# A change to a kernel

A Trainium2 kernel in raw Bass. Each change is traced through the code before it is run; then its result is given, and at the end why.

## The inputs

From the reference program:

~~~python
kernel_name = 'mk_conv_preact_d2_conv_nhwc64_r2_232b6f'
~~~

The reference program's inputs, by name, type and shape:

~~~text
x: float32 [8, 128, 128, 32]
L0_conv_w15: float32 [5, 5, 96, 32]
L0_conv_b15: float32 [32]
L0_conv_w25: float32 [5, 5, 32, 32]
L0_conv_b25: float32 [32]
L0_conv_w13: float32 [3, 3, 96, 32]
L0_conv_b13: float32 [32]
L0_conv_w23: float32 [3, 3, 32, 32]
L0_conv_b23: float32 [32]
L0_conv_w12: float32 [2, 2, 96, 32]
L0_conv_b12: float32 [32]
L0_conv_w22: float32 [2, 2, 32, 32]
L0_conv_b22: float32 [32]
L0_conv_wd1: float32 [3, 3, 32, 32]
L0_conv_bd1: float32 [32]
L0_conv_wd2: float32 [3, 3, 32, 32]
L0_conv_bd2: float32 [32]
L0_conv_wd3: float32 [3, 3, 32, 32]
L0_conv_bd3: float32 [32]
L0_conv_wca: float32 [1, 1, 32, 96]
L0_conv_bca: float32 [96]
L0_conv_wcb: float32 [3, 3, 128, 32]
L0_conv_bcb: float32 [32]
L0_conv_bn_gamma: float32 [32]
L0_conv_bn_beta: float32 [32]
L0_conv_bn_mean: float32 [32]
L0_conv_bn_var: float32 [32]
L0_conv_whf: float32 [1, 1, 96, 32]
L0_conv_bhf: float32 [32]
L1_conv_codebook: float32 [512, 32]
~~~

## The kernel

This version passes the check below. Parts that the changes do not touch are left out, as marked.

~~~python
import numpy as np
import concourse.bass as bass
from concourse import mybir
from concourse.alu_op_type import AluOpType as ALU
from contextlib import ExitStack
ACT = mybir.ActivationFunctionType
F32 = mybir.dt.float32
F32R = mybir.dt.float32r
U32 = mybir.dt.uint32
P = 128
IMAGES, HEIGHT, WIDTH, CH = 8, 128, 128, 32
CODES = 512
ROWS = HEIGHT // 2
COLS = WIDTH // 2
BLK = 4
JN = COLS // BLK
PAD = 2
RP = ROWS + 2 * PAD
HALF = JN // 2
# ... lines 20 to 28 stand in the diff
KST = PARTS * CH + 2
LEAK = 0.3
PRIMED = 1
GN_EPS, BN_EPS = 1e-5, 1e-3
LL, HL, LH, HH = range(4)
BANDS = (LH, HL, HH)
CONVS = {
    "w15": (3, (-2, -1, 0, 1, 2), (-2, -1, 0, 1, 2)),
    "w13": (3, (-1, 0, 1), (-1, 0, 1)),
    "w25": (1, (-2, -1, 0, 1, 2), (-2, -1, 0, 1, 2)),
    "w12": (3, (0, 1), (0, 1)),
    "w23": (1, (-1, 0, 1), (-1, 0, 1)),
    "w22": (1, (0, 1), (0, 1)),
    "wd1": (1, (-2, 0, 2), (-2, 0, 2)),
    "wd2": (1, (-2, 0, 2), (-2, 0, 2)),
    "wd3": (1, (-2, 0, 2), (-2, 0, 2)),
    "wca": (3, (0,), (0,)),
# ... lines 46 to 59 stand in the diff
SLOTS, FIRST = weight_slots()
NW = FIRST["end"]
ORDER = ["w15", "w13", "w25", "w12", "w23", "w22", "wd1", "wd2", "wd3"]
GROUP = {}
# ... lines 64 to 66 left out
for _m in range(3):
    for _h in range(2):
        GROUP["wca", _m, _h] = len(GROUP)
for _n in ("whf", "wcb"):
    for _h in range(2):
        GROUP[_n, _h] = len(GROUP)
NG = len(GROUP)
RING = 4
assert NG % RING == 0
COL = {n: i for i, n in enumerate(["b15", "b13", "b12", "b25", "b23", "b22", "bd1", "bd2", "bd3", "bca0", "bca1",
                                   "bca2", "bcb", "bn_gamma", "bn_beta", "bn_mean", "bn_var", "bhf"])}
# ... lines 78 to 122 stand in the diff
MAKER = {"w25": "w15", "w23": "w13", "w22": "w12", "wd2": "wd1", "wd3": "wd2", "wca": "wd3"}
LEAKY = ORDER
HAS_EDGE = ["w15", "w13", "w12", "wd1", "wd2"]
def last_products():
    seen = {}
    for i, x in enumerate(PLAN):
        if x[0] == "mm":
            key = ("wca", x[3], x[2]) if x[1] == "wca" else (x[1], x[2])
# ... lines 131 to 147 stand in the diff
        def sb(name, shape, dt=F32):
            return ctx.enter_context(nc.sbuf_tensor(name, shape, dt))
        def sem(name):
            return ctx.enter_context(nc.semaphore(name))
# ... lines 152 to 154 left out
        gmean = sb("gmean", [P, P])
# ... lines 156 to 159 left out
        cst = sb("cst", [P, CODES], F32R)
        yh = sb("yh", [P, 2, 2, P], F32R)
        yl = sb("yl", [P, 2, 2, P], F32R)
        yst = sb("yst", [P, 2, BLK, 2, P], F32R)
        xnat = sb("xnat", [P, 2, CW])
        xord = sb("xord", [P, 2, CW])
        xt = sb("xt", [P, 2, 2, 2, 2, ROWS])
        sd = sb("sd", [P, 2, 2, 2, ROWS])
        chigh = xt[:, 0].rearrange("p w j e i -> p (w j e i)").bitcast(F32R)
# ... lines 169 to 175 stand in the diff
        z = sb("z", [P, 2, HALF, ROWS])
        wtmp = z[:, :].rearrange("p e (j s) i -> p e j s i", s=2)
        ync = sb("ync", [P, 2, CW])
        vqc = sb("vqc", [P, 2, CW])
        idx = sb("idx", [P, 2, 16, 8], U32)
        top8 = sb("top8", [P, 4, 8])
        st1 = sb("st1", [P, XCHUNKS, 6])
        st2 = sb("st2", [P, XCHUNKS, 6])
# ... lines 184 to 189 left out
        scale1 = sb("scale1", [P, 1])
        shift1 = sb("shift1", [P, 1])
# ... lines 192 to 202 left out
        ring = [ctx.enter_context(nc.psum_tensor(f"ring{i}", [P, HALF, ROWS], F32)) for i in range(RING)]
        score = [ctx.enter_context(nc.psum_tensor(f"score{i}", [P, CODES], F32)) for i in range(4)]
        s_w = {n: sem(f"s_w_{n}") for n in CONVS}
# ... lines 206 to 209 left out
        s_xT = sem("s_xT")
        s_xord = sem("s_xord")
        s_xev = sem("s_xev")
        s_dwt = sem("s_dwt")
        s_agg = [sem(f"s_agg{i}") for i in range(2)]
        s_mean = [sem(f"s_mean{i}") for i in range(2)]
        s_dev = [sem(f"s_dev{i}") for i in range(2)]
        s_var = [sem(f"s_var{i}") for i in range(2)]
        s_veps = [sem(f"s_veps{i}") for i in range(2)]
# ... lines 219 to 224 stand in the diff
        s_leaky = sem("s_leaky")
# ... lines 226 to 232 stand in the diff
        s_cbs = sem("s_cbs")
        s_bias = sem("s_bias")
        s_parts = sem("s_parts")
        s_yh = sem("s_yh")
# ... lines 237 to 239 left out
        s_idx = sem("s_idx")
        s_yT = sem("s_yT")
        s_yev = sem("s_yev")
# ... lines 243 to 252 left out
        LEAKY_TILE = {"w15": ha, "w13": hb, "w12": ha, "wd1": ha, "wd2": hb, "wd3": ha}
# ... lines 254 to 263 left out
        def own(tile, half, rows=slice(PAD, PAD + ROWS)):
            return tile[:, half * HALF:(half + 1) * HALF, rows]
        def raw(par, slot):
            return bands[par][:, slot // 2, :, slot % 2, :]
        @block.sync
        def _(sp):
            def load(b, k):
                wait(sp, s_xord, XCHUNKS * b + k - 1)
                for e in range(2):
                    sp.dma_start(xnat[e * ROWS:(e + 1) * ROWS, k % 2, :],
                                 xv[b, e, :, k * CW:(k + 1) * CW] if isinstance(b, int) else
                                 xv[bass.ds(b, 1), e, :, k * CW:(k + 1) * CW].rearrange("b i n -> (b i) n")
                                 ).then_inc(s_x[k % 2], 16)
            def store(v, c):
                sp.wait_ge(s_add, PRIMED + XCHUNKS * v + c + 1)
                for e in range(2):
                    sp.dma_start(ov[v, e, :, c * CW:(c + 1) * CW] if isinstance(v, int) else
                                 ov[bass.ds(v, 1), e, :, c * CW:(c + 1) * CW].rearrange("b i n -> (b i) n"),
                                 vqc[e * ROWS:(e + 1) * ROWS, c % 2, :]).then_inc(s_store[c % 2], 16)
            for dst, src in ((idn, ident), (gmean, group_mean), (prm, params), (cb4, codes4), (pmask, part_mask)):
                sp.dma_start(dst[:, :], src[:, :]).then_inc(s_const, 16)
            for k in range(XCHUNKS):
                load(0, k)
            def stack(v, j):
                if j >= 2:
                    wait_apart(sp, s_tile, TILES * v + JTILES * (j - 1), s_passed[2])
                sp.wait_ge(s_yl, JN * v + j + 1)
                for k, part in enumerate((yh, yl, yh)):
                    for g in range(BLK):
# ... lines 293 to 312 stand in the diff
        @block.tensor
        def _(pe):
            def transpose4(dst, src, last):
# ... lines 316 to 336 stand in the diff
            def bias2(v):
                pe.wait_ge(s_neg, v + 1)
                pe.wait_ge(s_cbs, v + 1)
                nc.tensor.matmul(score[2][:, :], factors[:, :], cbs[:, :], start=True, stop=True)\
# ... lines 341 to 378 stand in the diff
                    elif half == 0:
                        pe.wait_ge(s_edge, len(HAS_EDGE) * b + HAS_EDGE.index(MAKER[n]) + 1)
                elif n == "wd1":
                    if kind == 0:
                        pe.wait_ge(s_sum, 2 * b + half + 1)
# ... lines 384 to 396 stand in the diff
                key = ("wca", m, half) if n == "wca" else (n, half)
                first, last = SPAN[key]
                g = GROUP[key]
                if i == first:
                    wait(pe, s_free, NG * b + g - (RING - 1))
                if (n, half, m, kind) not in seen:
                    seen.add((n, half, m, kind))
# ... lines 404 to 413 stand in the diff
                elif i in MAP_DONE:
                    t.then_inc(s_cbmap, 1)
            def body(b, par, conv, quant, nxt):
                seen, v = set(), b - 1
                for i, step in enumerate(PLAN):
                    what = step[0]
# ... lines 420 to 444 stand in the diff
        @block.scalar
        def _(act):
            for n in CONVS:
                hi = min([f for f in FIRST.values() if f > FIRST[n]])
                act.dma_start(w_sb[:, FIRST[n]:hi, :], weights[:, FIRST[n]:hi, :]).then_inc(s_w[n], 16)
            def col(name):
                return prm[:, COL[name]:COL[name] + 1]
            def edge_copy(tiles):
# ... lines 453 to 458 stand in the diff
                bank = ring[g % RING]
                act.wait_ge(s_grp, NG * b + g + 1)
                if n in LEAKY:
                    wait(act, s_leaky, len(LEAKY) * 2 * b + g - 1)
                    nc.scalar.activation(z[:, g % 2], bank[:, :, :], ACT.Identity, bias=col("b" + n[1:]))\
# ... lines 464 to 482 stand in the diff
                    t.then_inc(s_free, 1)
                else:
                    nc.scalar.activation(br[0][:, half * HALF:(half + 1) * HALF, :], bank[:, :, :],
                                         ACT.Identity, bias=bnbh[:, :], scale=bnsh[:, :])
                    t = nc.scalar.activation(br[1][:, half * HALF:(half + 1) * HALF, :], bank[:, :, :],
                                             ACT.Sigmoid, bias=bnb[:, :], scale=bns[:, :])
                    t.then_inc(s_free, 1)
            def high(v, par, j):
                act.wait_ge(s_agg[1], v + 1)
                if j >= 2:
                    act.wait_ge(s_yst[j % 2], STACKED * ((JN // 2) * v + j // 2))
                nc.scalar.copy(yh[:, j % 2], bands[par][:, :, j].rearrange("p w e i -> p w (e i)"))\
                    .then_inc(s_yh, 1)
            def xorder(b, k):
                act.wait_ge(s_x[k % 2], 32 * ((XCHUNKS // 2) * b + k // 2 + 1))
                wait(act, s_xT, XCHUNKS * b + k - 1)
                src = xnat[:, k % 2, :].rearrange("p (j g w c) -> p w j g c", g=4, w=2, c=CH)
                dst = xord[:, k % 2, :].rearrange("p (w j g c) -> p w j g c", w=2, g=4, c=CH)
# ... lines 501 to 538 stand in the diff
                                             ACT.Identity, bias=0.0, scale=scale1[p, :])
                t.then_inc(s_hfw, 1)
            def body(b, par, conv, quant, nxt):
                v = b - 1
                for i, step in enumerate(PLAN):
                    what = step[0]
                    if nxt and i == 0:
                        for k in range(2):
                            xorder(b + 1, k)
                    if quant and what == "mean2":
                        for j in range(2):
                            high(v, 1 - par, j)
                    elif quant and what == "tile":
                        if step[1] % JTILES == JTILES // 2 and step[1] // JTILES + 2 < JN:
                            high(v, 1 - par, step[1] // JTILES + 2)
# ... lines 554 to 583 stand in the diff
            def after(ins, sem, value):
                ins.then_inc(sem, 1)
                dve.wait_ge(sem, value)
            def statistics(which, n, sem, base):
                dve.wait_ge(s_mean[which], n + 1)
                after(nc.vector.tensor_copy(mall[which][:, :], score[0][:, 0:1]), sem, base + 1)
                after(nc.vector.tensor_tensor(dev[which][:, :], mv[which][:, 0:1], mall[which][:, :],
                                              ALU.subtract), sem, base + 2)
                nc.vector.scalar_tensor_tensor(out=vsum[which][:, :], in0=dev[which][:, :],
                                               scalar=dev[which][:, :], in1=mv[which][:, 1:2], op0=ALU.mult,
                                               op1=ALU.add).then_inc(s_dev[which], 1)
            def variance(which, n):
                dve.wait_ge(s_var[which], n + 1)
                nc.vector.tensor_scalar_add(veps[which][:, :], score[1][:, 0:1], GN_EPS).then_inc(s_veps[which], 1)
                dve.wait_ge(s_rstd[which], n + 1)
            NSTEP = 2 * XCHUNKS + 4
            def xchunk(n, par, k):
                base = NSTEP * n + 2 * k
                dve.wait_ge(s_xev, XCHUNKS * n + k + 1)
                slot = xt[:, k % 2]
                nc.vector.bn_stats(st1[:, k, :], slot.rearrange("p w j e i -> p (w j e i)"))
                wait(dve, s_dwt, XCHUNKS * n + k)
                nc.vector.tensor_tensor(sd[:, 0], slot[:, 0], slot[:, 1], ALU.add).then_inc(s_dn, 1)
                nc.vector.tensor_tensor(sd[:, 1], slot[:, 1], slot[:, 0], ALU.subtract).then_inc(s_dn, 1)
                dve.wait_ge(s_dn, base + 2)
                js = slice(2 * k, 2 * k + 2)
                pair = sd[:, :].rearrange("p s j e i -> p e j s i")
                nc.vector.tensor_tensor(bands[par][:, 0, js], pair[:, 0], pair[:, 1], ALU.add)
                nc.vector.tensor_tensor(bands[par][:, 1, js], pair[:, 1], pair[:, 0], ALU.subtract)\
                    .then_inc(s_dwt, 1)
            def aggregate1(n):
                wait_apart(dve, s_dwt, XCHUNKS * (n + 1), s_passed[0])
                nc.vector.bn_aggr(mv[0][:, :], st1[:, :, :]).then_inc(s_agg[0], 1)
            def mean1(n):
# ... lines 618 to 624 stand in the diff
                dve.wait_ge(s_dn, NSTEP * (n + 1))
                nc.vector.tensor_scalar(shift1[:, :], mall[0][:, :], rstd[0][:, :], -2.0, ALU.mult, ALU.mult)\
                    .then_inc(s_norm, 1)
            def leaky(b, n, half):
                g = GROUP[n, half]
                js = slice(half * HALF, (half + 1) * HALF)
                dst = own(LEAKY_TILE[n][0], half) if n in LEAKY_TILE else br[("w25", "w23", "w22").index(n)][:, js, :]
                dve.wait_ge(s_free, NG * b + g + 1)
                nc.vector.scalar_tensor_tensor(out=dst, in0=z[:, g % 2], scalar=LEAK, in1=z[:, g % 2],
                                               op0=ALU.mult, op1=ALU.max).then_inc(s_leaky, 1)
            def branch_sum(b, half):
                js = slice(half * HALF, (half + 1) * HALF)
                dve.wait_ge(s_leaky, len(LEAKY) * 2 * b + GROUP["w22", half] + 1)
                after(nc.vector.tensor_tensor(br[0][:, js, :], br[0][:, js, :], br[1][:, js, :], ALU.add),
                      s_dc, 2 * b + half + 1)
                nc.vector.tensor_tensor(own(hb[0], half), br[0][:, js, :], br[2][:, js, :], ALU.add)\
                    .then_inc(s_sum, 1)
            QSTEP = 1 + 2 + 4 * 4 + 1 + 2 + 1 + 3
            def finish(v, par):
                bn = bands[par]
                part = wtmp[:, :].rearrange("p e j s i -> p s j e i")
                base = QSTEP * v
# ... lines 647 to 653 stand in the diff
                    .then_inc(s_dq, 1)
                nc.vector.scalar_tensor_tensor(out=raw(par, LH), in0=raw(par, LH), scalar=0.25, in1=br[2][:, :, :],
                                               op0=ALU.mult, op1=ALU.add).then_inc(s_band, 1)
                dve.wait_ge(s_dq, base + 3)
                dve.wait_ge(s_band, v + 1)
                for r in range(4):
                    js = slice(r * JN // 4, (r + 1) * JN // 4)
                    at = base + 4 + 4 * r
# ... lines 662 to 665 left out
                    dve.wait_ge(s_dq, at + 1)
# ... lines 667 to 670 left out
                    dve.wait_ge(s_dq, at + 3)
# ... lines 672 to 685 left out
            def bias2(v):
                base = QSTEP * v + 23
                hh, lo, bb = slice(0, 2 * CH), slice(2 * CH, 3 * CH), slice(3 * CH, KST)
                dve.wait_ge(s_cbs, v + 1)
                nc.vector.tensor_copy(cst[hh, :], cbs[hh, :])
                after(nc.vector.tensor_copy(chigh[lo, :], cbs[lo, :]), s_dq, base + 1)
                nc.vector.tensor_tensor(cst[lo, :], cbs[lo, :], chigh[lo, :], ALU.subtract)
                dve.wait_ge(s_bias, v + 1)
                after(nc.vector.tensor_copy(chigh[bb, :], score[2][bb, :]), s_dq, base + 2)
                after(nc.vector.scalar_tensor_tensor(out=brest[bb, :], in0=chigh[bb, :], scalar=pmask[bb, 0:1],
                                                     in1=score[2][bb, :], op0=ALU.mult, op1=ALU.add),
# ... lines 697 to 710 stand in the diff
            def body(b, par, conv, quant, nxt):
                v = b - 1
                if quant:
                    finish(v, 1 - par)
                for i, step in enumerate(PLAN):
                    what = step[0]
                    if quant and what == "mean2":
                        statistics(1, v, s_dq, QSTEP * v + 20)
                    elif quant and what == "var2":
# ... lines 720 to 749 left out
            def col(name):
                return prm[:, COL[name]:COL[name] + 1]
            nc.vector.tensor_scalar_add(bnv[:, :], col("bn_var"), BN_EPS).then_inc(s_bnv, 1)
# ... lines 753 to 759 left out
            nc.vector.tensor_scalar_mul(bhfh[:, :], col("bhf"), 0.5).then_inc(s_bn, 1)
# ... lines 761 to 767 left out
        def _(pool):
            def rsqrt(dst, src, done):
                nc.gpsimd.tensor_tensor(dst[:, :], src[:, :], power[:, :], ALU.pow).then_inc(done, 1)
            def norm(which, n):
                pool.wait_ge(s_veps[which], n + 1)
                rsqrt(rstd[which], veps[which], s_rstd[which])
            def gather(v, t):
                c, k = t // CTILES, t % CTILES
                if k == 0:
                    pool.wait_ge(s_store[c % 2], PRIMED + 32 * ((XCHUNKS // 2) * v + c // 2))
                wait_apart(pool, s_idx, TILES * v + t + 1, s_passed[1])
# ... lines 779 to 782 left out
            def low(v, par, j):
                pool.wait_ge(s_yh, JN * v + j + 1)
                nc.gpsimd.tensor_tensor(yl[:, j % 2], bands[par][:, :, j].rearrange("p w e i -> p w (e i)"),
                                        yh[:, j % 2], ALU.subtract).then_inc(s_yl, 1)
            def add(v, c):
                pool.wait_ge(s_yev, XCHUNKS * v + c + 1)
                pool.wait_ge(s_gather[c % 2], 256 * ((XCHUNKS // 2) * v + c // 2 + 1))
                nc.gpsimd.tensor_tensor(vqc[:, c % 2, :], vqc[:, c % 2, :], ync[:, c % 2, :], ALU.add)\
                    .then_inc(s_add, 1)
            def attend(b, m):
                for half in range(2):
                    js = slice(half * HALF, (half + 1) * HALF)
                    pool.wait_ge(s_free, NG * b + GROUP["wca", m, half] + 1)
                    nc.gpsimd.tensor_tensor(own(hf[m][0], half), own(hf[m][0], half), br[m][:, js, :], ALU.mult)\
                        .then_inc(s_phf, 1)
            def body(b, par, conv, quant, nxt):
                v = b - 1
                for i, step in enumerate(PLAN):
                    what = step[0]
# ... lines 802 to 806 left out
                    elif quant and what == "tile":
                        t = step[1]
                        if t % JTILES == JTILES // 2 and t // JTILES + 2 < JN:
                            low(v, 1 - par, t // JTILES + 2)
                        gather(v, t)
                        if t % CTILES == 5 and t > CTILES:
                            add(v, t // CTILES - 1)
                    elif nxt and what == "var1":
                        norm(0, b + 1)
                    elif conv and what == "mm":
# ... lines 817 to 830 stand in the diff
            pool.wait_ge(s_zero, 1)
            pool.wait_ge(s_bnv, 1)
            rsqrt(bnr, bnv, s_bnr)
            norm(0, 0)
# ... lines 835 to 855 stand in the diff
    from concourse.bass_utils import run_bass_kernel_spmd
    nc = bacc.Bacc("TRN2", target_bir_lowering=False, num_devices=1)
    a = {k.replace("L0_conv_", ""): np.ascontiguousarray(v) for k, v in inputs.items()}
    weights = np.concatenate([block_matrices(a[n], n) for n in CONVS], axis=1)
    bca = a["bca"].reshape(3, CH)
    a.update(bca0=bca[0], bca1=bca[1], bca2=bca[2])
    params = np.stack([np.tile(a[n], BLK) for n in COL], axis=1)
# ... lines 863 to 881 left out
~~~

## The check

Each version is built for the chip and then run in the instruction-level simulator with its race detector on. The run must end, and the outputs must be finite and agree with the reference within bounds. A version can fail by a data race, a semaphore race, a deadlock, NaN or inf, wrong values, a read of memory that it has not written, or a refusal by the build. The simulator fills memory that was never written with NaN and refuses most reads of bytes that still belong to an earlier tile.

## Change 1, to the kernel above

~~~diff
--- before.py
+++ after.py
@@ -20,9 +20,11 @@
 MAP = JN * ROWS
 XCHUNKS = 8
 CW = WIDTH // XCHUNKS * CH
+SIDE_LL = 3
 TILES = WIDTH
 JTILES = TILES // JN
 CTILES = TILES // XCHUNKS
+XTURN = 12
 BANKS = 4
 PARTS = 3
 STACKED = 16 * PARTS * BLK
@@ -46,14 +48,24 @@
     "wcb": (4, (-1, 0, 1), (-1, 0, 1)),
     "whf": (3, (0,), (0,)),
 }
-ONE_BY_ONE = ("wca", "whf")
+OWN, EDGE, LEFT, RIGHT = range(4)
+KINDS = {"w15": (OWN, EDGE), "w13": (OWN, LEFT, RIGHT), "w25": (OWN, EDGE), "w12": (OWN, RIGHT),
+         "w23": (OWN, EDGE), "w22": (OWN, EDGE), "wd1": (OWN, EDGE), "wd2": (OWN, EDGE), "wd3": (OWN, EDGE),
+         "wca": (OWN,), "wcb": (OWN, LEFT, RIGHT), "whf": (OWN,)}
+PACKED = {"w23": ((-1, False), (0, True)), "w22": ((0, True),)}
+def row_offsets(name, kind):
+    if kind == EDGE and name in PACKED:
+        return [off for off, _ in PACKED[name]]
+    return CONVS[name][1]
+def maps_of(name, kind):
+    return range(CONVS[name][0] if kind in (OWN, EDGE) else 1)
 def weight_slots():
     slots, first = {}, {}
-    for name, (maps, rows, _) in CONVS.items():
+    for name in CONVS:
         first[name] = len(slots)
-        for m in range(maps):
-            for kind in range(1 if name in ONE_BY_ONE else 2):
-                for ky in range(len(rows)):
+        for kind in KINDS[name]:
+            for m in maps_of(name, kind):
+                for ky in range(len(row_offsets(name, kind))):
                     slots[name, m, kind, ky] = len(slots)
     first["end"] = len(slots)
     return slots, first
@@ -78,45 +90,45 @@
 def make_plan():
     plan = []
     for n in ORDER:
-        maps, rows, _ = CONVS[n]
-        for kind in range(2):
+        for kind in KINDS[n]:
             for half in range(2):
-                for m in range(maps):
-                    for ky in range(len(rows)):
+                for m in maps_of(n, kind):
+                    for ky in range(len(row_offsets(n, kind))):
                         plan.append(("mm", n, half, m, kind, ky))
     for m in range(3):
         for half in range(2):
-            plan.append(("mm", "wca", half, m, 0, 0))
-    lead = 34
+            plan.append(("mm", "wca", half, m, OWN, 0))
+    for m in range(4):
+        if m == 3:
+            plan += [("mm", "whf", half, 2, OWN, 0) for half in range(2)]
+        for half in range(2):
+            for ky in range(3):
+                plan.append(("mm", "wcb", half, m, OWN, ky))
+        if m in (1, 2):
+            plan += [("mm", "whf", half, m - 1, OWN, 0) for half in range(2)]
+        plan.append(("cbmap", m))
+    for kind in (LEFT, RIGHT):
+        for half in range(2):
+            for ky in range(3):
+                plan.append(("mm", "wcb", half, 0, kind, ky))
+    lead, rear = 34, 30
     at = {lead: [("mean2",)], lead + 4: [("var2",)], lead + 8: [("bias2",)]}
-    steps = [x for c in range(XCHUNKS)
-             for x in [("ychunk", c)] + [("tile", t) for t in range(c * CTILES, (c + 1) * CTILES)]]
-    places = [i for i in range(lead + 12, len(plan) - 6)
-              if not (plan[i][1] in ("w22", "wd1", "wd2", "wd3") and plan[i][4] == 1)]
+    steps = []
+    for c in range(XCHUNKS):
+        steps.append(("ychunk", c))
+        for t in range(CTILES):
+            if t == XTURN:
+                steps.append(("xchunk", c))
+            steps.append(("tile", c * CTILES + t))
+    places = [i for i in range(lead + 12, len(plan) - rear)
+              if not (plan[i][1] in ("w22", "wd1", "wd2", "wd3") and plan[i][4] != OWN)]
     for k, x in enumerate(steps):
         at.setdefault(places[k * len(places) // len(steps)], []).append(x)
+    at.setdefault(len(plan) - rear, []).append(("mean1",))
+    at.setdefault(len(plan) - rear + 4, []).append(("var1",))
     out = []
     for i, x in enumerate(plan):
         out += at.get(i, [])
-        out.append(x)
-    cb = []
-    for m in range(4):
-        if m == 3:
-            cb += [("mm", "whf", half, 2, 0, 0) for half in range(2)]
-        for kind in range(2):
-            for half in range(2):
-                for ky in range(3):
-                    cb.append(("mm", "wcb", half, m, kind, ky))
-        if m in (1, 2):
-            cb += [("mm", "whf", half, m - 1, 0, 0) for half in range(2)]
-        cb.append(("cbmap", m))
-    for i, x in enumerate(cb):
-        if i % 2 == 0 and i // 2 < XCHUNKS:
-            out.append(("xchunk", i // 2))
-        if i == 26:
-            out.append(("mean1",))
-        if i == 30:
-            out.append(("var1",))
         out.append(x)
     return out
 PLAN = make_plan()
@@ -131,17 +143,29 @@
             seen.setdefault(key, []).append(i)
     return {k: (v[0], v[-1]) for k, v in seen.items()}
 SPAN = last_products()
-MAP_DONE = [max(j for j in range(i) if PLAN[j][0] == "mm") for i, x in enumerate(PLAN) if x[0] == "cbmap"][:3]
+MAP_DONE = [max(j for j in range(i) if PLAN[j][0] == "mm") for i, x in enumerate(PLAN) if x[0] == "cbmap"]
 EDGES = ((slice(0, P // 2), slice(1, JN), slice(0, JN - 1)),
          (slice(P // 2, P), slice(0, JN - 1), slice(1, JN)))
+SIDES = ((0, slice(P - CH, P), slice(0, JN - 1), slice(1, JN)),
+         (1, slice(0, CH), slice(1, JN), slice(0, JN - 1)))
 def wait(eng, sem, value):
     if not isinstance(value, int) or value > 0:
         eng.wait_ge(sem, value)
 def wait_apart(eng, sem, value, passed):
     wait(eng, sem, value)
     eng.sem_inc(passed, 1)
-def unit(c, t=None):
-    return (CTILES + 1) * c + (0 if t is None else 1 + t)
+def y_turn(c):
+    return (CTILES + 2) * c
+def x_turn(c):
+    return y_turn(c) + 1 + XTURN
+def tile_turn(t):
+    c, k = divmod(t, CTILES)
+    return y_turn(c) + 1 + k + (k >= XTURN)
+MEAN_TURN = y_turn(XCHUNKS)
+VAR_TURN = MEAN_TURN + 1
+TURNS = {x_turn(c): ("x", c) for c in range(XCHUNKS)}
+TURNS.update({y_turn(c): ("y", c) for c in range(XCHUNKS)})
+TURNS.update({tile_turn(t): ("tile", t) for t in range(TILES)})
 def conv_vq_kernel(nc, x, weights, params, codes4, codebook, ident, group_mean, part_mask, out):
     ctx = ExitStack()
     with ctx:
@@ -169,7 +193,8 @@
         brest = sd[:, :].rearrange("p s j e i -> p (s j e i)")
         bands = [sb(f"bands{i}", [P, 2, JN, 2, ROWS]) for i in range(2)]
         hf = [[sb(f"hf{m}{k}", [P, JN, RP]) for k in range(2)] for m in range(3)]
-        lln = [sb(f"lln{k}", [P, JN, RP]) for k in range(2)]
+        lln = sb("lln", [P, JN, RP])
+        side = [sb(f"side{k}", [P, JN, RP]) for k in range(2)]
         ha = [sb(f"ha{k}", [P, JN, RP]) for k in range(2)]
         hb = [sb(f"hb{k}", [P, JN, RP]) for k in range(2)]
         br = [sb(f"br{m}", [P, JN, ROWS]) for m in range(3)]
@@ -219,6 +244,7 @@
         s_rstd = [sem(f"s_rstd{i}") for i in range(2)]
         s_norm = sem("s_norm")
         s_lln = sem("s_lln")
+        s_side = sem("s_side")
         s_hfw = sem("s_hfw")
         s_grp = sem("s_grp")
         s_free = sem("s_free")
@@ -226,7 +252,7 @@
         s_edge = sem("s_edge")
         s_sum = sem("s_sum")
         s_phf = sem("s_phf")
-        s_pedge = sem("s_pedge")
+        s_pside = sem("s_pside")
         s_cbmap = sem("s_cbmap")
         s_band = sem("s_band")
         s_neg = sem("s_neg")
@@ -293,20 +319,19 @@
                         sp.dma_start(yst[k * CH:(k + 1) * CH, j % 2, g].bitcast(F32),
                                      part[g * CH:(g + 1) * CH, j % 2].bitcast(F32)).then_inc(s_yst[j % 2], 16)
             def body(b, par, conv, quant, nxt):
+                early = 4 if quant else XCHUNKS
                 if nxt:
-                    for k in range(2):
+                    for k in range(early):
                         load(b + 1, k)
                 if quant:
                     for j in range(JN):
                         stack(b - 1, j)
                         if j >= 4 and j % 2 == 0:
                             store(b - 1, j // 2 - 2)
-                    store(b - 1, XCHUNKS - 2)
-                if nxt:
-                    for k in range(2, XCHUNKS):
-                        load(b + 1, k)
-                if quant:
-                    store(b - 1, XCHUNKS - 1)
+                        if nxt and j % 2 and early <= j // 2 + 3 < XCHUNKS:
+                            load(b + 1, j // 2 + 3)
+                    for c in range(XCHUNKS - 2, XCHUNKS):
+                        store(b - 1, c)
             rounds(sp, body)
             for i in range(2):
                 sp.wait_ge(s_store[i], PRIMED + 32 * (XCHUNKS // 2) * IMAGES)
@@ -316,21 +341,29 @@
                 for n in range(4):
                     t = nc.tensor.transpose(dst[:, n * P:(n + 1) * P], src(n), idn[:, :])
                 t.then_inc(last, 1)
-            def xchunk(b, k):
+            def bank_free(v, u, quant, nxt):
+                u -= BANKS
+                while u >= 0:
+                    what, k = TURNS[u]
+                    if what == "x" and nxt:
+                        pe.wait_ge(s_xev, XCHUNKS * (v + 2) + k + 1)
+                        return
+                    if what == "y" and quant:
+                        pe.wait_ge(s_yev, XCHUNKS * v + k + 1)
+                        return
+                    if what == "tile" and quant:
+                        pe.wait_ge(s_idx, TILES * v + k + 1)
+                        return
+                    u -= BANKS
+                if quant:
+                    pe.wait_ge(s_parts, v + 1)
+            def xchunk(b, k, bank):
                 pe.wait_ge(s_xord, XCHUNKS * b + k + 1)
-                if k == 0:
-                    wait(pe, s_veps[0], b)
-                if k >= 4:
-                    pe.wait_ge(s_xev, XCHUNKS * b + k - 3)
-                else:
-                    wait(pe, s_idx, TILES * (b - 1))
-                transpose4(score[k % 4], lambda n: xord[:, k % 2, n * P:(n + 1) * P], s_xT)
-            def combine(which, src, col, ready, n, done):
+                transpose4(score[bank], lambda n: xord[:, k % 2, n * P:(n + 1) * P], s_xT)
+            def combine(which, src, bank, ready, n, done):
                 pe.wait_ge(ready, n + 1)
-                nc.tensor.matmul(score[col][:, 0:1], gmean[:, :], src, start=True, stop=True).then_inc(done, 1)
+                nc.tensor.matmul(score[bank][:, 0:1], gmean[:, :], src, start=True, stop=True).then_inc(done, 1)
             def mean(which, n):
-                if which == 0:
-                    pe.wait_ge(s_xev, XCHUNKS * (n + 1))
                 combine(which, mv[which][:, 0:1], 0, s_agg[which], n, s_mean[which])
             def var(which, n):
                 combine(which, vsum[which][:, :], 1, s_dev[which], n, s_var[which])
@@ -341,38 +374,30 @@
                     .then_inc(s_bias, 1)
             def yview(par, wp, j):
                 return bands[par][:, wp, j].rearrange("p e i -> p (e i)")
-            def bank_free(v, u):
-                if u < BANKS:
-                    pe.wait_ge(s_parts, v + 1)
-                    return
-                c, t = divmod(u - BANKS, CTILES + 1)
-                if t == 0:
-                    pe.wait_ge(s_yev, XCHUNKS * v + c + 1)
-                else:
-                    pe.wait_ge(s_idx, TILES * v + CTILES * c + t)
             def ychunk(v, par, c):
-                bank_free(v, unit(c))
-                transpose4(score[unit(c) % BANKS], lambda n: yview(par, n % 2, 2 * c + n // 2), s_yT)
+                transpose4(score[y_turn(c) % BANKS], lambda n: yview(par, n % 2, 2 * c + n // 2), s_yT)
             def tile(v, t):
-                c, j = t // CTILES, t // JTILES
-                u = unit(c, t % CTILES)
-                bank_free(v, u)
+                j = t // JTILES
                 if t % JTILES == 0:
                     pe.wait_ge(s_yst[j % 2], STACKED * ((JN // 2) * v + j // 2 + 1))
                 wp, g = t % JTILES // BLK, t % BLK
-                nc.tensor.matmul(score[u % BANKS][:, :], yst[0:KST, j % 2, g, wp], cst[0:KST, :],
+                nc.tensor.matmul(score[tile_turn(t) % BANKS][:, :], yst[0:KST, j % 2, g, wp], cst[0:KST, :],
                                  start=True, stop=True).then_inc(s_tile, 1)
-            def sources(n, m):
-                if n in ("w15", "w13", "w12"):
-                    return hf[m]
+            def source(n, m, kind):
+                if kind in (LEFT, RIGHT):
+                    return side[kind - LEFT]
+                if n == "wcb" and m == 0:
+                    return lln
                 if n == "wcb":
-                    return lln if m == 0 else hf[m - 1]
-                if n == "whf":
-                    return hf[m]
-                return {"w25": ha, "w23": hb, "w22": ha, "wd1": hb, "wd2": ha, "wd3": hb, "wca": ha}[n]
-            def inputs_ready(b, n, half, m, kind, new):
+                    return hf[m - 1][0]
+                if n in ("w15", "w13", "w12", "whf"):
+                    return hf[m][kind]
+                return {"w25": ha, "w23": hb, "w22": ha, "wd1": hb, "wd2": ha, "wd3": hb, "wca": ha}[n][kind]
+            def inputs_ready(b, n, half, m, kind):
                 if n == "w15" and half == 0:
                     pe.wait_ge(s_hfw, 6 * b + (m + 1 if kind == 0 else m + 4))
+                elif n == "w13" and kind == LEFT and half == 0:
+                    pe.wait_ge(s_side, b + 1)
                 elif n in MAKER and m == 0:
                     if kind == 0:
                         pe.wait_ge(s_leaky, len(LEAKY) * 2 * b + GROUP[MAKER[n], half] + 1)
@@ -384,13 +409,14 @@
                     elif half == 0:
                         pe.wait_ge(s_yedge, b + 1)
                 elif n == "wcb":
-                    if m == 0:
-                        if half == 0 and kind == 0:
+                    if kind != OWN:
+                        if kind == LEFT and half == 0:
+                            pe.wait_ge(s_pside, b + 1)
+                    elif m == 0:
+                        if half == 0:
                             pe.wait_ge(s_lln, b + 1)
-                    elif kind == 0:
+                    else:
                         pe.wait_ge(s_phf, 6 * b + 2 * (m - 1) + half + 1)
-                    elif half == 0:
-                        pe.wait_ge(s_pedge, 3 * b + m)
                 elif n == "whf" and m == 2:
                     pe.wait_ge(s_phf, 6 * b + 2 * m + half + 1)
             def product(i, b, n, half, m, kind, ky, seen):
@@ -404,10 +430,10 @@
                     if isinstance(b, int) and b == 0 and ("w", n) not in seen:
                         seen.add(("w", n))
                         pe.wait_ge(s_w[n], 16)
-                    inputs_ready(b, n, half, m, kind, seen)
-                di = CONVS[n][1][ky]
+                    inputs_ready(b, n, half, m, kind)
+                di = row_offsets(n, kind)[ky]
                 t = nc.tensor.matmul(ring[g % RING][:, :, :], w_sb[:, SLOTS[n, m, kind, ky], :],
-                                     own(sources(n, m)[kind], half, slice(PAD + di, PAD + di + ROWS)),
+                                     own(source(n, m, kind), half, slice(PAD + di, PAD + di + ROWS)),
                                      start=(i == first), stop=(i == last))
                 if i == last:
                     t.then_inc(s_grp, 1)
@@ -420,25 +446,34 @@
                     if what == "mm" and conv:
                         product(i, b, *step[1:], seen)
                     elif quant and what == "mean2":
+                        wait(pe, s_veps[0], b + 1 if conv else b)
+                        wait(pe, s_idx, TILES * v)
                         mean(1, v)
                     elif quant and what == "var2":
                         var(1, v)
                     elif quant and what == "bias2":
                         bias2(v)
                     elif quant and what == "ychunk":
+                        bank_free(v, y_turn(step[1]), quant, nxt)
                         ychunk(v, 1 - par, step[1])
                     elif quant and what == "tile":
+                        bank_free(v, tile_turn(step[1]), quant, nxt)
                         tile(v, step[1])
                     elif nxt and what == "xchunk":
-                        xchunk(b + 1, step[1])
+                        bank_free(v, x_turn(step[1]), quant, nxt)
+                        xchunk(b + 1, step[1], x_turn(step[1]) % BANKS)
                     elif nxt and what == "mean1":
+                        if quant:
+                            pe.wait_ge(s_idx, TILES * (v + 1))
                         mean(0, b + 1)
                     elif nxt and what == "var1":
                         var(0, b + 1)
             pe.wait_ge(s_const, 16 * 5)
             pe.wait_ge(s_init, 1)
             for k in range(XCHUNKS):
-                xchunk(0, k)
+                if k >= BANKS:
+                    pe.wait_ge(s_xev, k - BANKS + 1)
+                xchunk(0, k, k % BANKS)
             mean(0, 0)
             var(0, 0)
             rounds(pe, body)
@@ -453,6 +488,16 @@
                 for p, src, dst in EDGES:
                     t = nc.scalar.copy(tiles[1][p, dst, PAD:PAD + ROWS], tiles[0][p, src, PAD:PAD + ROWS])
                 return t
+            def packed_copy(tiles, both):
+                near = (0, 3) if both else (0,)
+                for group in near:
+                    src, dst = EDGES[group // 2][1:]
+                    for shift in range(2):
+                        to = abs(group - shift)
+                        t = nc.scalar.copy(tiles[1][to * CH:(to + 1) * CH, dst, PAD:PAD + ROWS],
+                                           tiles[0][group * CH:(group + 1) * CH, src,
+                                                    PAD + shift:PAD + shift + ROWS])
+                return t
             def evacuate(b, key):
                 g = GROUP[key]
                 n, half = key[0], key[-1]
@@ -464,19 +509,23 @@
                         .then_inc(s_free, 1)
                     if half == 1 and n in HAS_EDGE:
                         act.wait_ge(s_leaky, len(LEAKY) * 2 * b + g + 1)
-                        edge_copy(LEAKY_TILE[n]).then_inc(s_edge, 1)
+                        fill = packed_copy(LEAKY_TILE[n], n == "w13") if n in ("w13", "w12") else \
+                            edge_copy(LEAKY_TILE[n])
+                        fill.then_inc(s_edge, 1)
                     if half == 1 and n == "w22":
                         act.wait_ge(s_sum, 2 * b + 2)
                         edge_copy(hb).then_inc(s_yedge, 1)
                 elif n == "wca":
                     m = key[1]
-                    t = nc.scalar.activation(br[m][:, half * HALF:(half + 1) * HALF, :], bank[:, :, :],
-                                             ACT.Sigmoid, bias=col(f"bca{m}"))
-                    t.then_inc(s_free, 1)
+                    nc.scalar.activation(br[m][:, half * HALF:(half + 1) * HALF, :], bank[:, :, :],
+                                         ACT.Sigmoid, bias=col(f"bca{m}")).then_inc(s_free, 1)
                     if m == 2 and half == 1:
                         for k in range(3):
                             act.wait_ge(s_phf, 6 * b + 2 * k + 2)
-                            edge_copy(hf[k]).then_inc(s_pedge, 1)
+                            for to, near, src, dst in SIDES:
+                                t = nc.scalar.copy(side[to][k * CH:(k + 1) * CH, dst, PAD:PAD + ROWS],
+                                                   hf[k][0][near, src, PAD:PAD + ROWS])
+                        t.then_inc(s_pside, 1)
                 elif n == "whf":
                     t = nc.scalar.activation(br[2][:, half * HALF:(half + 1) * HALF, :], bank[:, :, :],
                                              ACT.Identity, bias=bhfh[:, :], scale=0.5)
@@ -501,38 +550,39 @@
                 for w in range(2):
                     t = nc.scalar.copy(dst[:, w], src[:, w])
                 t.then_inc(s_xord, 1)
-            def xcopy(b, k):
+            def xcopy(b, k, bank):
                 if k + 2 < XCHUNKS:
                     xorder(b, k + 2)
                 act.wait_ge(s_xT, XCHUNKS * b + k + 1)
                 wait(act, s_dwt, XCHUNKS * b + k - 1)
-                nc.scalar.copy(xt[:, k % 2].rearrange("p w j e i -> p (w j e i)"), score[k % 4][:, :])\
+                nc.scalar.copy(xt[:, k % 2].rearrange("p w j e i -> p (w j e i)"), score[bank][:, :])\
                     .then_inc(s_xev, 1)
             def ycopy(v, c):
                 act.wait_ge(s_yT, XCHUNKS * v + c + 1)
                 act.wait_ge(s_add, PRIMED + XCHUNKS * v + max(c - 1, 0))
                 dst = ync[:, c % 2, :].rearrange("p (j g w c) -> p j w g c", g=4, w=2, c=CH)
-                src = score[unit(c) % BANKS][:, :].rearrange("p (j w g c) -> p j w g c", g=4, w=2, c=CH)
+                src = score[y_turn(c) % BANKS][:, :].rearrange("p (j w g c) -> p j w g c", g=4, w=2, c=CH)
                 for j in range(2):
                     t = nc.scalar.copy(dst[:, j], src[:, j])
                 t.then_inc(s_yev, 1)
             def normal_ll(n, par):
                 act.wait_ge(s_norm, n + 1)
-                wait(act, s_cbmap, 3 * (n - 1) + 1)
-                src = raw(par, LL)
-                nc.scalar.activation(lln[0][:, :, PAD:PAD + ROWS], src, ACT.Identity, bias=shift1[:, :],
-                                     scale=scale1[:, :])
-                for p, s, d in EDGES:
-                    t = nc.scalar.activation(lln[1][p, d, PAD:PAD + ROWS], src[p, s], ACT.Identity,
-                                             bias=shift1[p, :], scale=scale1[p, :])
-                t.then_inc(s_lln, 1)
+                wait(act, s_cbmap, 4 * (n - 1) + 1)
+                nc.scalar.activation(lln[:, :, PAD:PAD + ROWS], raw(par, LL), ACT.Identity, bias=shift1[:, :],
+                                     scale=scale1[:, :]).then_inc(s_lln, 1)
             def normal_own(n, par, m):
-                if m < 2:
-                    wait(act, s_cbmap, 3 * (n - 1) + m + 2)
-                else:
-                    wait(act, s_grp, NG * n)
+                wait(act, s_cbmap, 4 * (n - 1) + m + 2)
                 nc.scalar.activation(hf[m][0][:, :, PAD:PAD + ROWS], raw(par, BANDS[m]), ACT.Identity,
                                      bias=0.0, scale=scale1[:, :]).then_inc(s_hfw, 1)
+            def normal_side(n, par):
+                for to, near, src, dst in SIDES:
+                    for q in range(4):
+                        band = raw(par, LL if q == SIDE_LL else BANDS[q])
+                        t = nc.scalar.activation(side[to][q * CH:(q + 1) * CH, dst, PAD:PAD + ROWS],
+                                                 band[near, src], ACT.Identity,
+                                                 bias=shift1[near, :] if q == SIDE_LL else 0.0,
+                                                 scale=scale1[near, :])
+                t.then_inc(s_side, 1)
             def normal_edge(n, par, m):
                 for p, s, d in EDGES:
                     t = nc.scalar.activation(hf[m][1][p, d, PAD:PAD + ROWS], raw(par, BANDS[m])[p, s],
@@ -554,30 +604,31 @@
                     elif quant and what == "ychunk":
                         ycopy(v, step[1])
                     elif nxt and what == "xchunk":
-                        xcopy(b + 1, step[1])
-                    elif nxt and what == "cbmap" and step[1] == 2:
+                        xcopy(b + 1, step[1], x_turn(step[1]) % BANKS)
+                    elif nxt and what == "cbmap" and step[1] == 3:
                         normal_ll(b + 1, 1 - par)
-                        normal_own(b + 1, 1 - par, 0)
-                        normal_own(b + 1, 1 - par, 1)
+                        for m in range(3):
+                            normal_own(b + 1, 1 - par, m)
                     elif conv and what == "mm":
                         for key, (_, last) in SPAN.items():
                             if last == i:
                                 evacuate(b, key)
                 if nxt:
-                    normal_own(b + 1, 1 - par, 2)
                     for m in range(3):
                         normal_edge(b + 1, 1 - par, m)
+                    normal_side(b + 1, 1 - par)
             act.wait_ge(s_zero, 1)
             act.wait_ge(s_bn, 1)
             for k in range(2):
                 xorder(0, k)
             for k in range(XCHUNKS):
-                xcopy(0, k)
+                xcopy(0, k, k % BANKS)
             normal_ll(0, 0)
             for m in range(3):
                 normal_own(0, 0, m)
             for m in range(3):
                 normal_edge(0, 0, m)
+            normal_side(0, 0)
             rounds(act, body)
         @block.vector
         def _(dve):
@@ -618,7 +669,7 @@
                 statistics(0, n, s_dn, NSTEP * n + 2 * XCHUNKS)
             def var1(n, par):
                 variance(0, n)
-                wait(dve, s_hfw, 6 * n)
+                wait(dve, s_side, n)
                 nc.vector.tensor_scalar_mul(scale1[:, :], rstd[0][:, :], 0.5).then_inc(s_dn, 1)
                 nc.vector.tensor_scalar(resid[par][:, :], rstd[0][:, :], 0.25, 0.25, ALU.mult, ALU.add)\
                     .then_inc(s_dn, 1)
@@ -647,7 +698,7 @@
                 dve.wait_ge(s_free, NG * (v + 1))
                 after(nc.vector.tensor_tensor(br[0][:, :, :], br[0][:, :, :], br[1][:, :, :], ALU.mult),
                       s_dq, base + 1)
-                dve.wait_ge(s_hfw, 6 * v + 6)
+                dve.wait_ge(s_side, v + 1)
                 nc.vector.scalar_tensor_tensor(out=raw(par, LL), in0=raw(par, LL), scalar=0.25, in1=br[0][:, :, :],
                                                op0=ALU.mult, op1=ALU.add).then_inc(s_dq, 1)
                 nc.vector.tensor_scalar(bn[:, :, :, 1], bn[:, :, :, 1], resid[par][:, :], None, ALU.mult)\
@@ -697,14 +748,14 @@
                       s_dq, base + 3)
                 nc.vector.tensor_copy(cst[bb, :], brest[bb, :]).then_inc(s_parts, 1)
             def maximum(v, t):
-                u = unit(t // CTILES, t % CTILES)
+                u = tile_turn(t)
                 if t % CTILES == 0:
                     c = t // CTILES
                     dve.wait_ge(s_add, PRIMED + XCHUNKS * v + max(c - 1, 0))
                 wait_apart(dve, s_tile, TILES * v + t + 1, s_passed[0])
                 nc.vector.max(top8[:, t % 4, :], score[u % BANKS][:, :]).then_inc(s_top, 1)
             def index(v, t):
-                u = unit(t // CTILES, t % CTILES)
+                u = tile_turn(t)
                 wait_apart(dve, s_top, TILES * v + t + 1, s_passed[0])
                 nc.vector.max_index(idx[:, t // CTILES % 2, t % CTILES, :], top8[:, t % 4, :],
                                     score[u % BANKS][:, :]).then_inc(s_idx, 1)
@@ -817,14 +868,12 @@
                         for m in range(3):
                             if SPAN["wca", m, 1][1] == i:
                                 attend(b, m)
-                        if quant and SPAN["wca", 2, 1][1] == i:
-                            add(v, XCHUNKS - 1)
-                if quant and not conv:
+                if quant:
                     add(v, XCHUNKS - 1)
             for counter in (s_add, *s_store):
                 pool.sem_inc(counter, PRIMED)
             nc.gpsimd.memset(power[:, :], -0.5)
-            tiles = [t for pair in (*hf, lln, ha, hb) for t in pair]
+            tiles = [t for pair in (*hf, (lln,), side, ha, hb) for t in pair]
             for t in tiles:
                 last = nc.gpsimd.memset(t[:, :, :], 0.0)
             last.then_inc(s_zero, 1)
@@ -835,21 +884,37 @@
             rounds(pool, body)
     return nc
 def block_matrices(w, name):
-    maps, rows, cols = CONVS[name]
+    rows, cols = CONVS[name][1:]
     n = FIRST[name]
     out = np.zeros((BLK, CH, len([k for k in SLOTS if k[0] == name]), BLK, CH), w.dtype)
     for (conv, m, kind, ky), slot in SLOTS.items():
         if conv != name:
             continue
         for g in range(BLK):
-            at = g if kind == 0 else (g + BLK if g < BLK // 2 else g - BLK)
+            row, src = rows[ky], m
+            if kind == OWN:
+                at = g
+            elif kind == EDGE and name in PACKED:
+                row, both = PACKED[name][ky]
+                at = BLK if g < BLK // 2 else -1
+                if g in (1, 2):
+                    row += 1
+                    if not both:
+                        continue
+            elif kind == EDGE:
+                at = g + BLK if g < BLK // 2 else g - BLK
+            else:
+                at = -1 if kind == LEFT else BLK
+                src = {"wcb": {SIDE_LL: 0, 0: 1, 1: 2, 2: 3}}.get(name, {0: 0, 1: 1, 2: 2}).get(g)
+                if src is None:
+                    continue
             for to in range(BLK):
                 if at - to in cols:
-                    kx = cols.index(at - to)
+                    tap = w[rows.index(row), cols.index(at - to)]
                     if name == "wca":
-                        out[g, :, slot - n, to, :] = w[ky, kx, :, m * CH:(m + 1) * CH]
+                        out[g, :, slot - n, to, :] = tap[:, src * CH:(src + 1) * CH]
                     else:
-                        out[g, :, slot - n, to, :] = w[ky, kx, m * CH:(m + 1) * CH, :]
+                        out[g, :, slot - n, to, :] = tap[src * CH:(src + 1) * CH, :]
     return out.reshape(P, -1, P)
 def kernel(**inputs):
     import concourse.bacc as bacc
~~~

### Trace

1. Hunks in order.
 - Constants SIDE_LL and XTURN, and kind tables KINDS and PACKED. Weight slots are now per kind.
 - `make_plan`: EDGE products of w13, w12 and wcb become LEFT/RIGHT on `side`. Each xchunk moves among the tiles; mean1 sits at `len(plan) - rear` and var1 at `len(plan) - rear + 4`.
 - MAP_DONE has 4 entries. SIDES and turn functions map x, y and tile to the `score` banks.
 - `lln` becomes one tile and `side[0..1]` is added. s_side is new and s_pside replaces s_pedge.
 - SP: loads are spread over the stacks.
 - PE: `bank_free` is rewritten, with new waits at mean2 and mean1.
 - ACT: packed_copy, side copies, normal_side.
 - DVE: waits move from s_hfw to s_side. Pool: the last `add` moves to the body's end. Host: new block matrices.

2. Space. Slots before: 30+18+10+12+6+4+18+3+24+3 = 128. After: 30+15+10+8+5+3+18+3+18+3 = 113. That saves 15*512 = 7680 B per partition. Tiles change by one [16,68] fp32, +4352 B, so the total shrinks.

3. Side geometry. EDGES puts at = g+4 in the lower half from block j+1, so a column is 4j+g. LEFT is at = -1, group 3 of block j-1: SIDES has partitions 96:128, src 0:15, dst 1:16. RIGHT is at = 4, group 0 of j+1: partitions 0:32, src 1:16, dst 0:15. Both match `at = -1 if kind == LEFT else BLK`. Group q holds band q and group 3 holds LL. The wcb map {3:0, 0:1, 1:2, 2:3} agrees with OWN, where m=0 is lln and m is hf[m-1]; w13 and w12 have zero weights on group 3. Pointer operands are `scale1[near, :]`, on the input's partitions, and all starts are multiples of 32.

4. Packed kinds. For w13 into hb[1], group 0 gives to=0 (row i) and to=1 (row i+1); group 3 gives to=3 and to=2 (row i+1). Weights of w23: offset -1 uses only g 0 and 3; offset 0 gives g 0,3 row 0 and g 1,2 row 1. Rows -1, 0, 1 each occur once. Row i+1 at the bottom reads the zero pad. For w22, g 0,1 carry rows 0,1 at 4; g 2,3 have at=-1, where -1-to is never in (0,1), so the weights are zero. Does ha[1] then hold NaN there? It holds zeros or w15's edge, both finite.

5. Initial contents: `(*hf, (lln,), side, ha, hb)` clears lln and both sides, and ACT waits `s_zero`. The untouched columns (j=0 left, j=15 right) stay zero, since no copy targets them.

6. Bands hazard. Body b now writes bands[1-par] for image b+1 while image v=b-1 is still quantized from it. xchunk c writes j = 2c, 2c+1 after tile 16c+11. Readers:
 - ychunk c is earlier on PE.
 - high and low of j=2c+1 ran at t=16c-4 (or at mean2 for j 0,1).
 Is DVE ordered behind them? DVE waits s_xev, ACT waited s_xT, and PE had passed tile 16c+8, which waits `s_yst` for j=2c+1, following s_yl and s_yh. Matmuls complete in program order. High and low still to come use j >= 2c+3. Last trip, c=7: j 14, 15, read by t=108 and written after tile 123. Ordered.

7. Aliases. chigh is xt[:,0] and brest is sd. xcopy(b+1,0) overwrites xt[:,0] after PE's first x, which follows ychunk 0 and its wait on `s_parts`, raised by the last read of brest. DVE's sd write then follows s_xev. Closed.

8. Banks. y turns 18c use banks 0,2; x turns 18c+13 use 1,3. x0 at turn 13 looks at turn 9 = tile 8, s_idx 9. Tile 16 at turn 19 looks at turn 15, tile 13. Tile 15 at turn 17 looks at 13: with nxt it waits s_xev 8(b+1)+1; without, it falls to 9, tile 8, the true last user. Turns 0..3 wait s_parts.
 With quant off in body 0, x0 finds no turn and does not wait. Bank 1 then last held var(0,0), read by DVE before s_veps. PE had meanwhile waited s_hfw for w15, which follows s_norm and therefore that read. Bank 3 held x7 of image 0, evacuated before s_agg. c=2 finds turn 13.

9. mean1 writes bank 0 after s_idx 128(v+1) and s_agg, the latter behind all s_dwt and s_xev. var1 writes bank 1 after s_dev. In the next body mean2 waits s_veps[0] b+1, so DVE has read both; body 8 waits 8, the full count. bias2's bank 2 is covered by the same waits.

10. cbmap counts. MAP_DONE lands on wcb m0 half 1, whf m0 half 1, whf m1 half 1 and wcb m3 half 1. None is a group's last product, because whf ends at m2 and wcb ends in RIGHT, so the `elif` fires 4 times. normal_own m waits 4(n-1)+m+2, covering whf m and wcb m+1. normal_ll waits +1, covering wcb m0. s_grp order: whf groups 24, 25 finish before wcb 26, 27.

11. Side reuse. w13 LEFT waits s_side b+1; w13 RIGHT and w12 RIGHT follow on PE. The attended copies come after wca's last group, past those reads, and wcb LEFT waits s_pside b+1. normal_side(b+1) comes after ACT has waited s_grp of both wcb halves. hf[m][1] is read only by w15, so normal_edge is safe there too. Group 3 keeps the unattended LL as intended. DVE's scale1 write waits s_side n, and finish waits v+1, both after the last ACT readers.

12. Progress on SP. Early loads 0..3 need only xorder 0 and 1, done at i=0. load 4 follows stack 3 and needs xorder 2, in xcopy 0 near tile 12; stack 4 is needed only at tile 32. load 7 follows stack 9 and needs xorder 5, in xcopy 3 near tile 60; stack 10 serves tile 80. xorder 7 in xcopy 5 (tile 92) needs that load, reachable after tile 64. store 0 at j=4 needs add 0 at t=21. Gather of tile 112 needs store 5, after stack 14 and add 5 at t=101.

13. Progress elsewhere. Plan length is 230, so mean1 is at 200, the first product of wcb m=2; tiles occupy 46..199. ACT blocks on s_norm at cbmap 3, while PE needs only s_dev for var1. ACT at wca (2,1) waits s_phf from Pool, whose earlier work uses ACT steps already issued. add(v,7) at the end is awaited only by store 7 and the next body's ycopy and maximum. The DVE loop that places maximum, index and aggregate1 is left out. x has the same four-turn distance as y, so a lag up to two tiles fits; nothing printed shows a larger one.

14. Weighing: no fault was found. The riskiest new access is DVE's write of `bands[par][:, 0, js]` while the older image is read. It is closed by `dve.wait_ge(s_xev, XCHUNKS * n + k + 1)` behind PE's `s_yst` wait. The remaining doubt is the left-out DVE loop. The forecast is a pass.

Verdict before the run: it passes the check (chance of passing: 85 in 100).

### Result

The version passed the check.

## Why change 1 passed

A near version deadlocked:

~~~text
DeadlockException: Deadlock detected!
simulate(): machine quiescent with 26 timeline(s) still parked — deadlock:
  Core 0: PL waits for an instruction of its own.
  The program has branches, so an instruction said to be still to come may never run.
  Core 0: PL is stuck at I-12326 (TensorTensor, kernel.py:841): s_gather1 (Sem159) is 768 and must be >= 1024. PL I-11517 (DMACopy, kernel.py:831) adds 16 on each pass of its loop, and PL is stuck in that loop at I-12326; 255 more instructions would add to it.
[cut]
~~~

From that version to this one:

~~~diff
--- before.py
+++ after.py
@@ -869,7 +869,5 @@
                             if SPAN["wca", m, 1][1] == i:
                                 attend(b, m)
-                        if quant and SPAN["wca", 2, 1][1] == i:
-                            add(v, XCHUNKS - 1)
-                if quant and not conv:
+                if quant:
                     add(v, XCHUNKS - 1)
             for counter in (s_add, *s_store):
~~~

The place most easily broken is Pool's last `add(v, XCHUNKS - 1)`. It waits for `s_gather` to count every gather of chunk 7, and Pool itself issues those gathers.

In the earlier kernel the tiles were placed before `len(plan) - 6`, ahead of all `wca` products, so an add at the last `wca` product followed every gather.

The new plan appends the `wcb` and `whf` steps and spreads tiles up to `len(plan) - rear`. The plan has 230 entries, so the limit is 200, while the last `wca` product is entry 183. There are 134 places for 144 steps. Only steps 0 to 126 fall by entry 183, and step 126 is `("ychunk", 7)`. All 16 tiles of chunk 7 come later.

The near version kept the trigger `SPAN["wca", 2, 1][1] == i`. With v = 0 its add needs 256 * 4 = 1024 on `s_gather1`. Chunks 1, 3 and 5 give 768, the value in the message, which also says "PL waits for an instruction of its own".

This version runs the add under `if quant:` after the PLAN loop, when every `gather(v, t)` of the body has been issued.

On a chip. No chip run of this version is shown, and a pass in the simulator leaves that open.

The trace in hindsight. The forecast was right, but no step tests the wait that the near version breaks. Step 1 notes the move of the last add, and step 13 only lists who awaits it: "add(v,7) at the end is awaited only by store 7 and the next body's ycopy and maximum". That is true, yet it leaves out Pool's own gathers, which must precede the add.

The recount confirms 113 slots, 230 plan entries, mean1 at 200, the bank turns and the load and store trips.

Step 13 rested on the left-out DVE loop for the lag of `maximum` and `index`. The pass settles that doubt for the simulator, along with the ordering of the early `bands` writes.

To carry over. When a change re-spaces steps in a shared schedule, find each blocking wait tied to a fixed step and check that the increments its own in-order engine must issue still come earlier.
